# A change to a kernel

A Trainium2 kernel in Tile. Each change is traced through the code before it is run; then its result is given, and at the end why.

## The inputs

From the reference program:

~~~python
kernel_name = 'mk_seq_postln_d4_jaxref_r8_66d21c'
~~~

The reference program's inputs, by name, type and shape:

~~~text
L0_attn_tokens: float32 [8, 256, 128]
L0_attn_norm_w: float32 [128]
L0_attn_a: float32 [16, 64, 64]
L0_attn_b: float32 [16, 8, 64]
L0_attn_c: float32 [16, 64, 8]
L0_attn_skip: float32 [16, 8]
L0_attn_w_out: float32 [128, 128]
L0_attn_b_out: float32 [128]
L0_ffn_router_w: float32 [8, 128]
L0_ffn_w1: float32 [8, 128, 256]
L0_ffn_w2: float32 [8, 256, 128]
L1_attn_latent_queries: float32 [1, 64, 16, 8]
L1_attn_W_k: float32 [128, 128]
L1_attn_W_v: float32 [128, 128]
L1_attn_W_g: float32 [1024, 128]
L1_attn_W_p: float32 [128, 128]
L1_ffn_gate_w: float32 [64, 128]
L1_ffn_gate_bias: float32 [64]
L1_ffn_eg_w: float32 [64, 64, 128]
L1_ffn_eu_w: float32 [64, 64, 128]
L1_ffn_ed_w: float32 [64, 128, 64]
L1_ffn_sg_w: float32 [128, 128]
L1_ffn_su_w: float32 [128, 128]
L1_ffn_sd_w: float32 [128, 128]
L2_attn_Wq: float32 [128, 128]
L2_attn_Wk: float32 [128, 128]
L2_attn_Wv: float32 [128, 256]
L2_attn_Wg: float32 [128, 256]
L2_attn_Wgk: float32 [128, 4]
L2_attn_bgk: float32 [4]
L2_attn_Wo: float32 [256, 128]
L2_attn_gnorm_w: float32 [64]
L2_ffn_router_w: float32 [160, 128]
L2_ffn_expert_bias: float32 [160]
L2_ffn_w_gate: float32 [160, 64, 128]
L2_ffn_w_down: float32 [160, 128, 64]
L2_ffn_w_gate_shared: float32 [64, 128]
L2_ffn_w_down_shared: float32 [128, 64]
L3_attn_ln1_w: float32 [6, 128]
L3_attn_ln1_b: float32 [6, 128]
L3_attn_wq: float32 [6, 128, 128]
L3_attn_wk: float32 [6, 128, 128]
L3_attn_wv: float32 [6, 128, 128]
L3_attn_wo: float32 [6, 128, 128]
L3_attn_bo: float32 [6, 128]
L3_attn_ln2_w: float32 [6, 128]
L3_attn_ln2_b: float32 [6, 128]
L3_attn_w1: float32 [6, 128, 512]
L3_attn_w2: float32 [6, 512, 128]
L3_ffn_router_prob: float32 [4, 256, 4]
L3_ffn_norm_w: float32 [128]
L3_ffn_norm_b: float32 [128]
L3_ffn_q_w: float32 [128, 128]
L3_ffn_q_b: float32 [128]
L3_ffn_k_w: float32 [128, 128]
L3_ffn_k_b: float32 [128]
L3_ffn_v_w: float32 [128, 128]
L3_ffn_v_b: float32 [128]
L3_ffn_o_w: float32 [128, 128]
L3_ffn_o_b: float32 [128]
~~~

## The kernel

This version passes the check below. Parts that the changes do not touch are left out, as marked.

~~~python
from contextlib import ExitStack
import numpy as np
import concourse.bass as bass
import concourse.tile as tile
from concourse import mybir
from concourse.masks import make_identity
from concourse._compat import with_exitstack
F32 = mybir.dt.float32
I32 = mybir.dt.int32
U32 = mybir.dt.uint32
AF = mybir.ActivationFunctionType
ALU = mybir.AluOpType
AX = mybir.AxisListType
P = 128
B, T, D = 8, 256, 128
NT = B * T
NG = 4
GT = NT // NG
HT = NT // 2
TILE, BLOCK = 64, 8
EXPERTS, TOP = 160, 8
NEG = -1.0e30
class Lane:
    def __init__(self, tc, ctx, i):
        self.i = i
        self.small = ctx.enter_context(tc.tile_pool(name=f"small{i}", bufs=3))
        self.ps = ctx.enter_context(tc.tile_pool(name=f"ps_{i}", bufs=2, space=bass.MemoryType.PSUM))
        self.work = None
@with_exitstack
def tile_post_ln_blocks(ctx: ExitStack, tc: tile.TileContext, I, out: bass.AP):
    nc = tc.nc
    V, S, G, PE = nc.vector, nc.scalar, nc.gpsimd, nc.tensor
    const = ctx.enter_context(tc.tile_pool(name="const", bufs=1))
    lanes = [Lane(tc, ctx, i) for i in range(2)]
    norms = [ctx.enter_context(tc.tile_pool(name=f"norm{g}", bufs=2)) for g in range(NG)]
    xs = [ctx.enter_context(tc.tile_pool(name=f"xs{g}", bufs=2)) for g in range(NG)]
    dram = ctx.enter_context(tc.tile_pool(name="dram", bufs=1, space=bass.MemoryType.DRAM))
    def bank(pool):
        return pool.tile([P, 512], F32, tag=pool.name, name=pool.name)
    def quarters(t):
        return t.rearrange("p (a b) -> p a b", b=P)
    def load(pool, key, tag=None):
        ap = I[key]
        t = pool.tile(list(ap.shape), F32, tag=tag or key, name=tag or key)
        nc.sync.dma_start(out=t, in_=ap)
        return t
    def load_row(pool, key):
        n = I[key].shape[1]
        t = pool.tile([P, n], F32, tag=key, name=key)
        nc.sync.dma_start(out=t, in_=I[key].partition_broadcast(P))
        return t
    ident = const.tile([P, P], F32, tag="ident", name="ident")
    make_identity(nc, ident)
    magic = const.tile([P, 16], U32, tag="magic", name="magic")
    V.memset(magic, 0x5F3759E0)
    ones = const.tile([P, 160], F32, tag="ones", name="ones")
    V.memset(ones, 1.0)
    def bc_last(ap, n):
        return ap.unsqueeze(len(ap.shape)).to_broadcast(list(ap.shape) + [n])
    def inv_sqrt(pool, var, n, eps, scale=1.0):
        def t(tag, dt=F32):
            return pool.tile([P, n], dt, tag=f"{tag}{n}", name=tag)
# ... lines 63 to 76 left out
    def normalize(g, dst, src, eps=1e-5):
        st = norms[g].tile([P, 4, 6], F32, tag="bn_st", name="bn_st")
        mv = norms[g].tile([P, 4, 2], F32, tag="bn_mv", name="bn_mv")
# ... lines 80 to 83 left out
        off = norms[g].tile([P, 2], F32, tag="bn_off", name="bn_off")
# ... lines 85 to 93 left out
    def transpose4(src, pool):
        ps = quarters(bank(pool))
        for j in range(4):
            PE.transpose(ps[:, j, :], src[:, j, :], ident)
        return ps
    x, xT = [None] * NG, [None] * NG
    acc = [None] * NG
    def tokens(g, src):
        t = xs[g].tile([P, 4, D], F32, tag="x", name="x")
        normalize(g, t, src)
        return t
    def transposed(ln, g, src):
        t = xtp[g].tile([P, GT], F32, tag="xT", name="xT")
        S.copy(quarters(t), transpose4(src, ln.ps))
        return t
    def mixed(ln, g, src):
        x[g] = tokens(g, src)
        xT[g] = transposed(ln, g, x[g])
    def close(ln, g):
        y = xs[g].tile([P, GT], F32, tag="x", name="y")
        V.tensor_tensor(y, acc[g], xT[g], ALU.add)
        x[g] = tokens(g, transpose4(quarters(y), ln.ps))
        xT[g] = transposed(ln, g, x[g])
    def l0_attn(x):
        TB = 16
        cols = [slice(32 * c, 32 * c + 32) for c in range(4)]
        sides = [slice(0, 64), slice(64, 128)]
        with ExitStack() as es:
            wp = es.enter_context(tc.tile_pool(name="l0w", bufs=1))
            wk = es.enter_context(tc.tile_pool(name="l0k", bufs=2))
# ... lines 124 to 132 left out
            xnT = wp.tile([P, T // 2, 2, B], F32, tag="xnT", name="xnT")
            xd = wp.tile([P, T // 2, 2, 2, B], F32, tag="xd", name="xd")
            outsT = wp.tile([P, B, T], F32, tag="outsT", name="outsT")
            states = []
            for h in range(2):
                states.append([])
                for k in range(2):
                    t = wp.tile([P, TB * 4 * 32 + 8], F32, tag=f"st{h}{k}", name=f"st{h}{k}")
                    (V if h else G).memset(t, 0.0)
                    states[h].append(t)
            for g in range(NG):
                sq = wk.tile([P, 4, D], F32, tag="sq", name="sq")
                G.tensor_tensor(out=sq, in0=x[g], in1=x[g], op=ALU.mult)
                ms = lanes[g % 2].small.tile([P, 4], F32, tag="ms", name="ms")
                V.tensor_reduce(ms, sq, AX.X, ALU.add)
                r = inv_sqrt(norms[g], ms, 4, 1e-4, 1.0 / D)
                xs = wk.tile([P, 4, D], F32, tag="xs", name="xs")
# ... lines 150 to 162 left out
            ps_m = es.enter_context(tc.tile_pool(name="ps_s", bufs=4, space=bass.MemoryType.PSUM))
            HB = TB // 2
            def inputs(n):
# ... lines 166 to 169 left out
                def product(u, h, s, c):
                    return PE.matmul(
                        us[h][sides[c], :, u, s, :, c, :],
                        lhsT=b_sb[:, u, 4 * h + 2 * s + c, :],
                        rhs=xd[:, n // 2 : (n + HB) // 2, u, :, :],
                        start=(u == 0 and s == 0),
                        stop=False,
                        skip_group_check=True,
                    )
# ... lines 179 to 182 left out
                return us, todo
            def outputs(blk):
                st = [states[h][blk % 2][:, : TB * 4 * 32] for h in range(2)]
                st = [t.rearrange("p (t u k e z b) -> p t u k e z b", t=TB // 2, u=2, k=4, e=2, z=2) for t in st]
                pm = bank(lanes[blk % 2].ps)[:, : TB * 2 * B].rearrange(
                    "p (u t e b) -> p u t e b", u=2, t=TB // 2, e=2
                )
                ts = slice(blk * TB // 2, (blk + 1) * TB // 2)
                def product(u, k, q):
                    return PE.matmul(
                        pm[cols[q], u],
                        lhsT=c_sb[:, u, 2 * q + k, :],
                        rhs=st[q // 2][:, :, u, 2 * (q % 2) + k, :, 1, :],
                        start=(u == 0 and k == 0),
                        stop=(u == 1 and k == 1),
                        skip_group_check=True,
                    )
                def finish():
                    for u in range(2):
                        o = outsT[:, :, blk * TB : (blk + 1) * TB].rearrange("p b (t u) -> p t u b", u=2)[:, :, u]
                        V.scalar_tensor_tensor(o, xnT[:, ts, u], skip, pm[:, u, :, 0], ALU.mult, ALU.add)
                        V.tensor_tensor(o, pm[:, u, :, 1], o, ALU.add)
# ... lines 205 to 208 left out
            for f in todo:
                f()
            last = None
            def in_turn(m):
                nonlocal last
                if last is not None:
                    behind(m.ins, last, "steps in turn")
                last = m.ins
            outs, finish, ended = [], None, [[], []]
            prev = [states[h][1][:, (TB - 1) * 128 :] for h in range(2)]
            for n in range(T):
                t, blk = n % TB, n // TB
                if t == 0 and blk:
                    outs, finish = outputs(blk - 1)
                if n % HB == 0:
                    now, ins = us, []
                    if n + HB < T:
                        us, ins = inputs(n + HB)
                for h in range(2):
                    for s in range(2):
                        for c in range(2):
                            k = 2 * s + c
                            in_turn(PE.matmul(
                                now[h][sides[c], n % HB // 2, n % 2, s].rearrange("p e f b -> p (e f b)"),
                                lhsT=a_sb[:, n % 2, 4 * h + k, :],
                                rhs=prev[h][:, 32 * k + 8 * (1 - c) : 32 * k + 8 * (1 - c) + 32],
                                start=False,
                                stop=(n % HB == HB - 1),
                                skip_group_check=True,
                            ))
                    st = states[h][blk % 2]
                    made_by = S.activation(
                        st[:, t * 128 : t * 128 + 128].rearrange("p (k e z b) -> p k e z b", k=4, e=2, z=2)[:, :, :, 1],
                        now[h][:, n % HB // 2, n % 2].rearrange("p s e f b -> p (s e) f b"),
                        AF.Tanh,
                    ).ins
                    if t == 0 and blk > 1:
                        tc.add_manual_dep(
                            made_by, ended[h][blk - 2].name,
                            mybir.DependencyInfo(mybir.DependencyClass.Sync, mybir.DependencyReason.DATA),
                            reason="the buffer's last block is done",
                        )
                    if t == TB - 1:
                        ended[h].append(made_by)
                    prev[h] = st[:, t * 128 : t * 128 + 136]
                    if h == 0:
                        more, ins = ins[:2], ins[2:]
                    else:
                        more, outs = (outs[:4], outs[4:]) if n % 4 == 3 else ([], outs)
                    for f in more:
                        in_turn(f())
                    if finish and not outs:
                        finish()
                        finish = None
            outs, finish = outputs(T // TB - 1)
            for f in outs:
                f()
            finish()
            for g in range(NG):
                xb = wk.tile([P, 4, D], F32, tag="sq", name="xb")
                V.scalar_tensor_tensor(
                    xb, x[g], 2.0, bout.unsqueeze(1).to_broadcast([P, 4, D]), ALU.mult, ALU.add
                )
                ps = quarters(bank(lanes[g % 2].ps))
                for j in range(4):
                    i = 4 * g + j
                    PE.matmul(
                        ps[:, j, :],
                        lhsT=outsT[:, i // 2, (i % 2) * P : (i % 2) * P + P],
                        rhs=woT,
                        start=True,
                        stop=True,
                    )
                V.tensor_tensor(xb, ps, xb, ALU.add)
                mixed(lanes[g % 2], g, xb)
    def experts(half, name, units, func, comb_d, rows, gated=False, shared=None, also=None):
        chunk = 2
        for g in half:
            acc[g] = bank(ps_o)
        todo = []
        def down(w, h, g, begin, end):
            PE.matmul(acc[g], lhsT=w, rhs=h, start=begin, stop=end, skip_group_check=True)
        def run(u, wg, wu, wd, bc, begin, end):
            for i, g in enumerate(half):
                pg = bank(ps_m)
                PE.matmul(pg, lhsT=wg, rhs=xT[g], start=True, stop=True)
                h = mp.tile([P, GT], F32, tag="h", name="h", bufs=4)
                gate = S.activation(h, pg, func).ins
                if wu is not None:
                    pu = bank(ps_m)
                    PE.matmul(pu, lhsT=wu, rhs=xT[g], start=True, stop=True)
                    V.tensor_tensor(h, h, pu, ALU.mult)
                if bc is not None:
                    V.tensor_tensor(h, h, bc[:, i * GT : (i + 1) * GT], ALU.mult)
                if also is not None:
                    also(half[0] // 2, u, i, gate)
                todo.append((wd, h, g, begin, end))
                if len(todo) > 2:
                    down(*todo.pop(0))
        bc, have = None, None
        for u in range(units):
            c = u % chunk
            if c == 0:
                w = []
                for part in ("g", "u", "d") if gated else ("g", "d"):
                    t = mp.tile([P, chunk, P], F32, tag="w" + part, name="w" + part)
                    nc.sync.dma_start(out=t, in_=I[f"{name}_w{part}"][:, u : u + chunk, :])
                    w.append(t)
            if rows(u) != have:
                have = rows(u)
                bc = mp.tile([P, HT], F32, tag="bc", name="bc")
                n = P // len(have)
                for i, e in enumerate(have):
                    nc.sync.dma_start(
                        out=bc[i * n : (i + 1) * n, :], in_=comb_d[e : e + 1, :].partition_broadcast(n)
                    )
            run(
                u, w[0][:, c, :], w[1][:, c, :] if gated else None, w[-1][:, c, :], bc,
                u == 0, u == units - 1 and shared is None,
            )
        if shared is not None:
            run(units, *shared, None, False, True)
        while todo:
            down(*todo.pop(0))
    def l0_experts(half):
        experts(half, "F0", 16, AF.Gelu, comb0[half[0] // 2], lambda u: [u // 2], also=clear)
    def l1_experts(half):
        experts(half, "F1", 32, AF.Silu, comb1[half[0] // 2], lambda u: [2 * u, 2 * u + 1], True, shared1)
    def clear(h, u, i, after):
        n = places // (4 * P)
        at = u * 2 + i
        for b in range(at * n // 32, (at + 1) * n // 32):
            ld = nc.sync.dma_start(
                out=placed[h][b * 4 * P : (b + 1) * 4 * P, :].rearrange("(p c) d -> p c d", c=4),
                in_=zero.unsqueeze(1).to_broadcast([P, 4, D]),
            ).ins
            tc.add_manual_dep(
                ld, after.name, mybir.DependencyInfo(mybir.DependencyClass.Sync, mybir.DependencyReason.DATA),
                reason="behind the scan",
            )
    def to_dram(ln, g, comb_d, cg, n):
        ps = bank(ln.ps)
        for j in range(4):
            PE.transpose(ps[:n, j * P : (j + 1) * P], cg[:, j, :], ident)
        ct = ln.route.tile([P, GT], F32, tag="ct", name="ct")[:n]
        S.copy(ct, ps[:n])
        nc.sync.dma_start(out=comb_d[g // 2][:, (g % 2) * GT : (g % 2 + 1) * GT], in_=ct)
    own_blocks = EXPERTS // BLOCK
    blocks = own_blocks + HT * TOP // TILE // BLOCK
    places = blocks * BLOCK * TILE
    chosen, upto, count, weight = [None] * NG, [None] * NG, [None] * NG, [None] * NG
    row, share, placed_at = [None] * NG, [None] * NG, [None] * NG
    sums = [None] * NG
    placing = [[], []]
    rest = [None]
    tile_of = [None, None]
    def behind(ins, other, why):
        tc.add_manual_dep(
            ins, other.name, mybir.DependencyInfo(mybir.DependencyClass.NoSync, mybir.DependencyReason.DATA), reason=why
        )
    def pause(after):
        for _ in range(3):
            after, last = G.memset(idle, 0.0).ins, after
            behind(after, last, "a rest between transfers")
        rest[0] = after
    def ranks(ln, g, sel, cg, rk, part):
        n = EXPERTS
        chosen[g], weight[g] = sel, cg
        V.tensor_tensor(part[:, 0, :], sel[:, 0, :], sel[:, 1, :], ALU.add)
        for j in range(2):
            V.tensor_tensor(part[:, j + 1, :], part[:, j, :], sel[:, j + 2, :], ALU.add)
        for h in range(2):
            ps = bank(ln.ps)[:, : 2 * n].rearrange("p (a b) -> p a b", b=n)
            PE.matmul(ps, lhsT=upper, rhs=sel[:, 2 * h : 2 * h + 2, :], start=True, stop=False, skip_group_check=True)
            if h == 0:
                PE.matmul(ps[:, 1, :], lhsT=ones[:, :P], rhs=sel[:, 0, :], start=False, stop=True, skip_group_check=True)
            else:
                PE.matmul(ps, lhsT=ones[:, :P], rhs=part[:, :2, :], start=False, stop=True, skip_group_check=True)
            S.copy(rk[:, 2 * h : 2 * h + 2, :], ps)
        pc = bank(ln.ps)[:, :n]
        PE.matmul(pc, lhsT=ones[:, :P], rhs=part[:, 2, :], start=True, stop=True)
        cnt = pp.tile([P, EXPERTS], F32, tag=f"cnt{g % 2}", name="cnt")
        V.tensor_copy(cnt, pc)
        upto[g], count[g] = rk, cnt
    def plan(half):
        n = EXPERTS
        def t(tag, dt=F32):
            return pp.tile([P, n], dt, tag=tag, name=tag)
        c0, c1 = (count[g] for g in half)
        whole, size, end, jump = t("whole", U32), t("size"), t("end"), t("jump")
        V.tensor_tensor(size, c0, c1, ALU.add)
        V.tensor_scalar(size, size, TILE - 1.0, TILE - 1.0, ALU.add, ALU.max)
        V.tensor_copy(whole, size)
        V.tensor_scalar(whole, whole, 0xFFFFFFFF - (TILE - 1), None, ALU.bitwise_and)
        V.tensor_scalar(size, whole, -float(TILE), 0.0, ALU.add, ALU.max)
        V.tensor_tensor_scan(end, ones, size, 0.0, ALU.mult, ALU.add)
        et = pp.tile([P, 1], F32, tag="et", name="et")
        own = t("own_c")
        V.scalar_tensor_tensor(own, end, tile_at, ones, ALU.is_le, ALU.mult, accum_out=et)
        V.tensor_scalar(et, et, n - 1.0, None, ALU.min)
        pe = bank(lanes[0].ps)[:1, :P]
        PE.transpose(pe, et, ident)
        ei = pp.tile([1, P], I32, tag="ei", name="ei", bufs=2)
        V.tensor_copy(ei, pe)
        V.tensor_tensor(end, end, size, ALU.subtract)
        V.scalar_tensor_tensor(jump, end, TILE * (n - 1.0), first_at, ALU.add, ALU.subtract)
        placing[half[0] // 2] = []
        tile_of[half[0] // 2] = ei
        for g, c in zip(half, (None, c0)):
            place(lanes[g % 2], g, c, jump)
    def place(ln, g, before, jump):
        n, k, h = EXPERTS, TOP, g // 2
        at = upto[g]
        if before is not None:
            V.tensor_tensor(at, at, before.unsqueeze(1).to_broadcast([P, 4, n]), ALU.add)
        far = parts(ln, "gw", n)[0]
        V.scalar_tensor_tensor(
            far, at, float(TILE), jump.unsqueeze(1).to_broadcast([P, 4, n]), ALU.is_gt, ALU.mult
        )
        V.tensor_tensor(at, at, first_at.unsqueeze(1).to_broadcast([P, 4, n]), ALU.add)
        V.tensor_tensor(at, at, far, ALU.add)
        V.tensor_tensor(at, at, chosen[g], ALU.mult)
        p8 = ln.pick.tile([P, 4, 8], F32, tag="p8", name="p8")
        for j in range(4):
            V.max(out=p8[:, j, :], in_=at[:, j, :])
        p, q, rw = (ln.pick.tile([P, 4, k], U32, tag=f"pl{i}", name=f"pl{i}") for i in range(3))
        V.tensor_scalar(p, p8[:, :, :k], -1.0, None, ALU.add)
        V.tensor_scalar(rw, p, P - 1, 2, ALU.bitwise_and, ALU.logical_shift_left)
        V.tensor_scalar(q, p, 7, 3, ALU.logical_shift_right, ALU.bitwise_and)
        V.tensor_tensor(rw, rw, q, ALU.bitwise_or)
        V.tensor_scalar(p, p, 0xFFFFFFFF - (TILE * BLOCK - 1), None, ALU.bitwise_and)
        V.tensor_tensor(rw, rw, p, ALU.bitwise_or)
        row[g] = rw
        for j in range(4):
            for c in range(k):
                i = G.indirect_dma_start(
                    placed[h][:, :], bass.IndirectOffsetOnAxis(rw[:, j, c : c + 1], 0), x[g][:, j, :], None
                ).ins
                group = f"place{h}"
                if placing[h]:
                    tc.declare_no_dep(i, group=group, reason="no two tokens have the same row")
                tc.add_to_no_dep_group(group, i)
                placing[h].append(i)
                if rest[0] is not None:
                    behind(i, rest[0], "a rest between transfers")
                pause(i)
        placed_at[g] = at, p8
    def shares(ln, g):
        n, k = EXPERTS, TOP
        at, p8 = placed_at[g]
        w8 = ln.pick.tile([P, 4, 8], F32, tag="w8", name="w8")
        junk = ln.pick.tile([P, n], F32, tag="junk", name="junk", bufs=1)
        for j in range(4):
            for c in range(k):
                V.scalar_tensor_tensor(
                    junk, at[:, j, :], p8[:, j, c : c + 1], weight[g][:, j, :], ALU.is_equal, ALU.mult,
                    accum_out=w8[:, j, c : c + 1],
                )
        share[g] = w8
    def shared(ln, g):
        wg, wd = shared2
        m = wd.shape[0]
        h_ = silu2(ln.pick, m, bank(ln.ps), wg, xT[g])
        py = quarters(bank(ln.ps))
        for j in range(4):
            PE.matmul(py[:, j, :], lhsT=h_[:, j * P : (j + 1) * P], rhs=wd, start=True, stop=True)
        y = xs[g].tile([P, 4, D], F32, tag="x", name="yb")
        V.scalar_tensor_tensor(y, py, 0.5, x[g], ALU.mult, ALU.add)
        sums[g] = y
    def silu2(pool, m, ps, w, src):
        ps = ps[:m]
        PE.matmul(ps, lhsT=w, rhs=src, start=True, stop=True)
        t = pool.tile([P, GT], F32, tag="sh", name="sh", bufs=1)[:m]
        S.activation(t, ps, AF.Tanh, scale=0.5)
        V.scalar_tensor_tensor(t, t, 1.0, ps, ALU.add, ALU.mult)
        return t
    def routed_experts(half):
        hf = half[0] // 2
        n = TILE
        for blk in range(blocks):
            rows = slice(blk * BLOCK * TILE, (blk + 1) * BLOCK * TILE)
            xb = sp.tile([P, 4, D], F32, tag="xb", name="xb")
            ld = nc.sync.dma_start(out=xb, in_=placed[hf][rows, :].rearrange("(p c) d -> p c d", c=4)).ins
            for i in placing[hf]:
                tc.add_manual_dep(
                    ld, i.name, mybir.DependencyInfo(mybir.DependencyClass.Sync, mybir.DependencyReason.DATA),
                    reason="rows of the block",
                )
            w = sp.tile([P, BLOCK * 3 * n], F32, tag="w", name="w")
            if blk < own_blocks:
                es = slice(blk * BLOCK, (blk + 1) * BLOCK)
                wg = w[:, : BLOCK * n].rearrange("p (i c) -> p i c", c=n)
                wd = w[:, BLOCK * n : 2 * BLOCK * n].rearrange("p (i c) -> p i c", c=D)
                nc.sync.dma_start(out=wg, in_=I["F2_wg"][:, es, :])
                nc.sync.dma_start(out=wd, in_=I["F2_wd"][:, es.start // 2 : es.stop // 2, :])
                wd = [wd[i % 2 * n : (i % 2 + 1) * n, i // 2, :] for i in range(BLOCK)]
            else:
                at = (blk - own_blocks) * BLOCK
                es = nc.values_load_multi_w_load_instructions(
                    tile_of[hf][:, at : at + BLOCK], engines=[mybir.EngineType.SP], min_val=0, max_val=EXPERTS - 1,
                    skip_runtime_bounds_check_because="the numbers are held between 0 and the last expert",
                )[1]
                wg = w.rearrange("p (i c) -> p i c", c=3 * n)
                for i, e in enumerate(es):
                    nc.sync.dma_start(
                        out=wg[:, i, :], in_=I["F2_w"][bass.ds(e, 1), :, :].rearrange("e p c -> p (e c)")
                    )
                wd = [wg[i % 2 * n : (i % 2 + 1) * n, i, n:] for i in range(BLOCK)]
            xg = sp.tile([P, GT], F32, tag="xg", name="xg")
            V.tensor_copy(quarters(xg), transpose4(xb, ps_m))
            pg = bank(ps_m)[:, : GT // 2]
            pt = pg.rearrange("p (a b) -> p a b", b=n)
            for i in range(BLOCK):
                PE.matmul(
                    pt[i % 2 * n : (i % 2 + 1) * n, i // 2, :],
                    lhsT=wg[:, i, :n], rhs=xg[:, i * n : (i + 1) * n], start=True, stop=True,
                )
            h = xg[:, : GT // 2]
            S.activation(h, pg, AF.Tanh, scale=0.5)
            V.scalar_tensor_tensor(h, h, 1.0, pg, ALU.add, ALU.mult)
            h = h.rearrange("p (a b) -> p a b", b=n)
            po = quarters(bank(ps_o))
            for i in range(BLOCK):
                k = slice(i % 2 * n, (i % 2 + 1) * n)
                PE.matmul(po[k, i // 2, :], lhsT=h[k, i // 2, :], rhs=wd[i], start=True, stop=True)
            ob = sp.tile([P, 4, D], F32, tag="ob", name="ob")
            S.copy(ob, po)
            S.dma_start(out=made[hf][rows, :].rearrange("(p c) d -> p c d", c=4), in_=ob)
    def gather(ln, g):
        y = sums[g]
        for j in range(4):
            got = gp.tile([P, 8, D], F32, tag="got", name="got")
            for c in range(TOP):
                i = G.indirect_dma_start(
                    got[:, c, :], None, made[g // 2][:, :], bass.IndirectOffsetOnAxis(row[g][:, j, c : c + 1], 0)
                ).ins
                behind(i, rest[0], "a rest between transfers")
                pause(i)
            for c in range(TOP):
                V.scalar_tensor_tensor(
                    y[:, j, :], got[:, c, :], share[g][:, j, c : c + 1], y[:, j, :], ALU.mult, ALU.add
                )
        x[g] = tokens(g, y)
    def top_k(ln, dst, vals, work, n, k):
        m8 = ln.small.tile([P, 8], F32, tag="m8", name="m8")
        w2 = ln.pick.tile([P, 168], F32, tag="m_rep", name="m_rep", bufs=2)[:, : n + 8 - k]
        V.max(out=m8, in_=work)
        if k < 8:
            V.memset(m8[:, k:], NEG)
        V.match_replace(out=w2, in_to_replace=m8, in_values=work, imm_value=2.0 * NEG)
        V.tensor_tensor(dst, vals, w2[:, :n], ALU.not_equal)
        return m8
    def logits_of(ln, g, w, n):
        ps = bank(ln.ps)[:, : 4 * n].rearrange("p (a b) -> p a b", b=n)
        for j in range(4):
            PE.matmul(ps[:, j, :], lhsT=xT[g][:, j * P : (j + 1) * P], rhs=w, start=True, stop=True)
        return ps
    def route_tile(ln, n, tag):
        return ln.route.tile([P, 264], F32, tag=tag, name=tag)[:, : 4 * n].rearrange("p (a b) -> p a b", b=n)
    def parts(ln, tag, *sizes):
        t = ln.work.tile([P, sum(4 * n for n in sizes)], F32, tag=tag, name=tag)
        at, out = 0, []
        for n in sizes:
            out.append(t[:, at : at + 4 * n].rearrange("p (a b) -> p a b", b=n))
            at += 4 * n
        return out
    def divide(ln, sel, n, eps, scale):
        sm = ln.small.tile([P, 4], F32, tag="sm", name="sm")
        V.tensor_reduce(sm, sel, AX.X, ALU.add)
        if eps:
            V.tensor_scalar(sm, sm, eps, None, ALU.add)
        V.reciprocal(sm, sm)
        if scale != 1.0:
            V.tensor_scalar(sm, sm, scale, None, ALU.mult)
        V.tensor_tensor(sel, sel, bc_last(sm, n), ALU.mult)
    def l0_route(ln, g):
        lg, sel, ex = route_tile(ln, 14, "r1"), route_tile(ln, 8, "r2"), route_tile(ln, 8, "r3")
        ps = logits_of(ln, g, router0, 8)
        V.memset(lg[:, :, 8:], NEG)
        V.tensor_copy(lg[:, :, :8], ps)
        for j in range(4):
            m8 = top_k(ln, sel[:, j, :], lg[:, j, :8], lg[:, j, :], 8, 2)
            V.tensor_scalar(ex[:, j, :], lg[:, j, :8], m8[:, 0:1], None, ALU.subtract)
        S.activation(ex, ex, AF.Exp)
        V.tensor_tensor(ex, ex, sel, ALU.mult)
        divide(ln, ex, 8, 0.0, 1.0)
        to_dram(ln, g, comb0, ex, 8)
    def l1_route(ln, g):
        sc, ms, sel = route_tile(ln, 64, "r1"), route_tile(ln, 66, "r2"), route_tile(ln, 64, "r3")
        S.activation(sc, logits_of(ln, g, router1, 64), AF.Sigmoid)
        V.tensor_tensor(sc, sc, bias1.unsqueeze(1).to_broadcast([P, 4, 64]), ALU.add)
        gs = ln.small.tile([P, 4, 12], F32, tag="gs", name="gs")
        V.memset(gs[:, :, 8:], NEG)
        V.tensor_reduce(gs[:, :, :8], sc.rearrange("p a (g e) -> p a g e", e=8), AX.X, ALU.max)
        gm = ln.small.tile([P, 4, 8], F32, tag="gm", name="gm")
        for j in range(4):
            top_k(ln, gm[:, j, :], gs[:, j, :8], gs[:, j, :], 8, 4)
        V.memset(ms[:, :, 64:], NEG)
        for j in range(4):
            V.tensor_tensor(
                ms[:, j, :64].rearrange("p (g e) -> p g e", e=8),
                sc[:, j, :].rearrange("p (g e) -> p g e", e=8),
                bc_last(gm[:, j, :], 8),
                ALU.mult,
            )
            top_k(ln, sel[:, j, :], ms[:, j, :64], ms[:, j, :], 64, 6)
        V.tensor_tensor(sel, sel, ms[:, :, :64], ALU.mult)
        divide(ln, sel, 64, 1e-8, 1.0)
        to_dram(ln, g, comb1, sel, 64)
    def l2_route(ln, g):
        pr, sel, rk = parts(ln, "zb", 160, 160, 160)
        for h in range(2):
            ps = bank(ln.ps)[:, :320].rearrange("p (a b) -> p a b", b=160)
            for j in range(2):
                i = 2 * h + j
                PE.matmul(
                    ps[:, j, :], lhsT=xT[g][:, i * P : (i + 1) * P], rhs=router2, start=True, stop=True
                )
            V.tensor_tensor(
                pr[:, 2 * h : 2 * h + 2, :], ps, bias2.unsqueeze(1).to_broadcast([P, 2, 160]), ALU.add
            )
        S.activation(pr, pr, AF.Sigmoid)
        for j in range(4):
            top_k(ln, sel[:, j, :], pr[:, j, :], pr[:, j, :], 160, 8)
        V.tensor_tensor(pr, sel, pr, ALU.mult)
        divide(ln, pr, 160, 1e-9, 1.25)
        ranks(ln, g, sel, pr, rk, parts(ln, "vs", 160)[0])
        shared(ln, g)
    def l1_attn(es):
        H, L = 16, 64
        sc = 1.0 / np.sqrt(8.0)
        wp = es.enter_context(tc.tile_pool(name="a1w", bufs=1))
        for ln in lanes:
            ln.work = es.enter_context(tc.tile_pool(name=f"a1k{ln.i}", bufs=1))
        wkT, wksT, wvT, wgT, wpT, qblk = (
            load(wp, "A1_" + k) for k in ("wk", "wks", "wv", "wg", "wp", "q")
        )
        cos, sin, cmask, bmask = (load(wp, "A1_" + k) for k in ("cos", "sin", "cmask", "bmask"))
        def run(ln, g):
            wk = ln.work
            kT = wk.tile([P, 4, L], F32, tag="kT", name="kT")
            vs = wk.tile([P, 2, D], F32, tag="vs", name="vs")
            pT = wk.tile([P, 2, 8, P], F32, tag="pT", name="pT")
            xa = wk.tile([P, 4, L], F32, tag="xa", name="xa")
            S.copy(xa, quarters(xT[g])[:, :, :L])
            pk, pr = (bank(ln.ps)[:, : 4 * L].rearrange("p (a b) -> p a b", b=L) for _ in range(2))
            PE.matmul(pk, lhsT=wkT, rhs=xa, start=True, stop=True)
            PE.matmul(pr, lhsT=wksT, rhs=xa, start=True, stop=True)
            t = wk.tile([P, 4, L], F32, tag="rope", name="rope")
# ... lines 658 to 669 left out
            for jj in range(4):
# ... lines 671 to 674 left out
                s = wk.tile([P, 8, L], F32, tag="s", name="s", bufs=2)
# ... lines 676 to 678 left out
                m = ln.small.tile([P, 8], F32, tag="m", name="m")
# ... lines 680 to 682 left out
                z = ln.small.tile([P, 8], F32, tag="z", name="z")
# ... lines 684 to 691 left out
            xb = wk.tile([P, 4, D], F32, tag="s", bufs=2, name="xb")
            wT = wk.tile([P, GT], F32, tag="s", bufs=2, name="wT")
            for b in range(2):
                at = wk.tile([P, 8, D], F32, tag="at", name="at")
# ... lines 696 to 700 left out
                gT = wk.tile([P, 8, T], F32, tag="gT", name="gT")
                for h in range(2):
                    i = 2 * b + h
                    gs = wk.tile([P, H, L], F32, tag="gs", name="gs", bufs=2)
                    m = ln.small.tile([P, H], F32, tag="gm", name="gm")
# ... lines 706 to 715 left out
                    z = ln.small.tile([P, H], F32, tag="gz", name="gz")
# ... lines 717 to 734 left out
    def l2_attn(es):
        H, DK, DV = 4, 32, 64
        wp = es.enter_context(tc.tile_pool(name="a2w", bufs=1))
        for ln in lanes:
            ln.work = es.enter_context(tc.tile_pool(name=f"a2k{ln.i}", bufs=1))
# ... lines 740 to 743 left out
        def run(ln, g):
            wk, small = ln.work, ln.small
            qT = wk.tile([P, GT], F32, tag="qT", name="qT")
            kT = wk.tile([P, GT], F32, tag="kT", name="kT")
            z = small.tile([P, 4, H], F32, tag="z", name="z")
# ... lines 749 to 751 left out
            e = small.tile([P, 4, H], F32, tag="e", name="e")
            S.activation(e, z, AF.Abs)
            S.activation(e, e, AF.Exp, scale=-1.0)
            S.activation(e, e, AF.Ln, bias=1.0)
            V.tensor_scalar(z, z, 0.0, None, ALU.min)
            V.tensor_tensor(z, z, e, ALU.subtract)
            V.tensor_scalar(z, z, 1.0 / 16.0, None, ALU.mult)
            zb = wk.tile([P, 4, H, P], F32, tag="zb", name="zb")
# ... lines 760 to 765 left out
            ncum = small.tile([P, 4, H], F32, tag="ncum", name="ncum")
# ... lines 767 to 771 left out
            vs = wk.tile([P, 4, H * DV], F32, tag="vs", name="vs")
            gw = wk.tile([P, 4, H, DV], F32, tag="gw", name="gw")
# ... lines 774 to 780 left out
            xb = wk.tile([P, 4, D], F32, tag="xb", name="xb")
            oTs = []
            for b in range(2):
                c0, c1 = b * T, b * T + P
                decs = []
                for h in range(H):
# ... lines 787 to 789 left out
                    dec = wk.tile([P, 3 * P], F32, tag="dec", name="dec", bufs=5)
# ... lines 791 to 801 left out
                    V.tensor_tensor(dec, dec, ps[:, : 3 * P], ALU.mult)
                    decs.append(dec)
                po = bank(ln.ps)
                for h, dec in enumerate(decs):
# ... lines 806 to 810 left out
                o = wk.tile([P, 8, DV], F32, tag="o", name="o", bufs=2)
                po = po.rearrange("p (a d) -> p a d", d=DV)
                S.activation(o, po, AF.Square)
                ms = small.tile([P, 8], F32, tag="ms", name="ms")
# ... lines 815 to 818 left out
                oT = wk.tile([P, 4, P], F32, tag="oT", name="oT", bufs=2)
                S.copy(oT, transpose4(o.rearrange("p (k h) d -> p k (h d)", h=2), ln.ps))
                oTs.append(oT)
            py = quarters(bank(ln.ps))
            for b in range(2):
# ... lines 824 to 832 left out
    def l3_attn(es):
        H, DH, DEPTH = 8, 16, 6
        wp = es.enter_context(tc.tile_pool(name="a3w", bufs=1))
# ... lines 836 to 839 left out
        def normed(ln, g, src, k, i):
            zn = ln.work.tile([P, 4, D], F32, tag="zn", name="zn")
            normalize(g, zn, src)
            t = ln.work.tile([P, GT], F32, tag="nT", name="nT")
            S.activation(
                quarters(t), transpose4(zn, ln.ps), AF.Identity,
                bias=lnp[k + "_b"][:, i : i + 1], scale=lnp[k + "_w"][:, i : i + 1],
            )
            return t
        def layer(ln, g, y, i, wqv, wkk, wo, w1, w2):
            wk, small = ln.work, ln.small
            nT = normed(ln, g, y, "ln1", i)
            qs = wk.tile([P, 4 * H, DH], F32, tag="qs", name="qs")
            vs = wk.tile([P, 4, D], F32, tag="vs", name="vs")
            for hf in range(2):
# ... lines 855 to 860 left out
                m = small.tile([P, 2 * H], F32, tag="qm", name="qm")
# ... lines 862 to 865 left out
            z = small.tile([P, 4 * H], F32, tag="qz", name="qz")
# ... lines 867 to 871 left out
            ek = wk.tile([P, 2, T], F32, tag="ek", name="ek")
            nm = small.tile([P, 2], F32, tag="nm", name="nm")
            kz = small.tile([P, 2], F32, tag="kz", name="kz")
# ... lines 875 to 881 left out
            ks = wk.tile([P, 4, D], F32, tag="ks", name="ks")
            S.copy(ks, transpose4(ek.rearrange("p b (t c) -> p (b t) c", c=P), ln.ps))
            qT = wk.tile([P, GT], F32, tag="qT", name="qT")
            S.copy(quarters(qT), transpose4(qs.rearrange("p (j h) d -> p j (h d)", h=H), ln.ps))
            pc = quarters(bank(ln.ps))
            cx = wk.tile([P, 2, D], F32, tag="cx", name="cx")
# ... lines 888 to 900 left out
            aT = wk.tile([P, GT], F32, tag="zn", name="aT")
# ... lines 902 to 905 left out
            y1 = wk.tile([P, 4, D], F32, tag="y1", name="y1")
# ... lines 907 to 909 left out
            hT = wk.tile([P, 4, GT], F32, tag="hT", name="hT")
# ... lines 911 to 922 left out
            y2 = wk.tile([P, 4, D], F32, tag="y2", name="y2")
            V.tensor_tensor(y2, po, y1, ALU.add)
            return y2
        def run(half):
            for g in half:
                lanes[g].work = es.enter_context(tc.tile_pool(name=f"a3k{g}", bufs=1))
            return lambda: layers(half)
        def layers(half):
            y = {g: x[g] for g in half}
            for i in range(DEPTH):
                for g in half:
                    y[g] = layer(lanes[g], g, y[g], i, *w[i])
            for g in half:
                ln = lanes[g]
                xb = ln.work.tile([P, 4, D], F32, tag="zn", name="xb")
                V.tensor_tensor(xb, y[g], x[g], ALU.add)
                x[g] = tokens(g, xb)
        return run
    def l3_ffn(es):
        H, DH, SEG = 8, 16, 64
        width = [D >> e for e in range(4)]
        sc = D**-0.5
        wp = es.enter_context(tc.tile_pool(name="f3w", bufs=1))
# ... lines 946 to 949 left out
        for ln in lanes[:2]:
            ln.vals = wp.tile([P, 4, H, 32], F32, tag=f"vs{ln.i}", name=f"vs{ln.i}")
            G.memset(ln.vals, 1.0)
            ln.maxima = wp.tile([P, 2, 2, 2, 4, 32], F32, tag=f"mx{ln.i}", name=f"mx{ln.i}")
            G.memset(ln.maxima, 0.0)
            lanes[ln.i + 2].vals, lanes[ln.i + 2].maxima = ln.vals, ln.maxima
        ob = wp.tile([P, 2, D], F32, tag="ob", name="ob")
# ... lines 957 to 962 left out
        def run(ln, g, banks):
            wk = ln.work
            turn = [0]
            def score():
                turn[0] += 1
                return bank(banks[turn[0] % len(banks)])
            zn = wk.tile([P, 4, D], F32, tag="zn", name="zn")
            normalize(g, zn, x[g])
            nT = wk.tile([P, GT], F32, tag="nT", name="nT")
            S.activation(quarters(nT), transpose4(zn, ln.ps), AF.Identity, bias=nb, scale=nw)
            nT = nT.rearrange("p (b e c) -> p b e c", b=2, e=4)
            qk = wk.tile([P, 2, 2, GT], F32, tag="hT", name="qk")
# ... lines 975 to 998 left out
            at = wk.tile([P, 4, D], F32, tag="qs", name="at")
# ... lines 1000 to 1011 left out
            for b in range(2):
# ... lines 1013 to 1017 left out
                oT = wk.tile([P, 2, T], F32, tag="ek", name="oT")
                for r in range(2):
# ... lines 1020 to 1025 left out
                    for j in range(4):
                        ex = wk.tile([P, 2, T], F32, tag=("vs", "ks", "qT", "y2")[j], name="ex")
                        S.activation(ex, ps[j], AF.Exp, scale=sc)
                        exps.append(ex)
                    po = bank(ln.ps)[:, :T]
                    for t in range(2):
# ... lines 1032 to 1039 left out
                z = ln.small.tile([P, 2, 2, 4], F32, tag="qz", name="z")
# ... lines 1041 to 1046 left out
            aT = wk.tile([P, 4, P], F32, tag="nT", name="aT")
            S.copy(aT, transpose4(at, ln.ps))
            py = quarters(bank(ln.ps))
            xb = wk.tile([P, 4, D], F32, tag="y1", name="xb")
            for t in range(2):
# ... lines 1052 to 1057 left out
                for s in range(2):
                    m, sp = width[2 * t + s], slice(s * SEG, (s + 1) * SEG)
                    for b in range(2):
                        PE.matmul(pyt[sp, b, :m], lhsT=aT[:m, 2 * b + t, sp], rhs=wo[:m, :m], start=True, stop=True)
                    V.tensor_tensor(xbt[sp, :, :m], pyt[sp, :, :m], xbt[sp, :, :m], ALU.add)
            xn = tokens(g, xb)
            nc.sync.dma_start(out=out[g * GT : (g + 1) * GT, :].rearrange("(j p) d -> p j d", p=P), in_=xn)
        return run
    first, second = (0, 1), (2, 3)
    def stage(run, route, half):
        for g in half:
            ln = lanes[g % 2]
            close(ln, g)
            run(ln, g)
            route(ln, g)
    def gathers(half):
        for g in half:
            gather(lanes[g % 2], g)
    with ExitStack() as moe:
        mw = moe.enter_context(tc.tile_pool(name="moe_s", bufs=1, side="right"))
        pp = moe.enter_context(tc.tile_pool(name="plan", bufs=1, side="right"))
        xtp = [moe.enter_context(tc.tile_pool(name=f"xtp{g}", bufs=1, side="right")) for g in range(NG)]
        for ln in lanes:
            ln.pick = moe.enter_context(tc.tile_pool(name=f"pick{ln.i}", bufs=2, side="right"))
        first_at = mw.tile([P, EXPERTS], F32, tag="first_at", name="first_at")
        G.iota(first_at, pattern=[[TILE, EXPERTS]], base=0, channel_multiplier=0, allow_small_or_imprecise_dtypes=True)
        comb0 = [dram.tile([8, HT], F32, tag=f"comb0{h}", name=f"comb0{h}") for h in range(2)]
        comb1 = [dram.tile([64, HT], F32, tag=f"comb1{h}", name=f"comb1{h}") for h in range(2)]
        idle = mw.tile([P, 176], F32, tag="idle", name="idle")
        x0 = []
        with ExitStack() as es:
            xp = es.enter_context(tc.tile_pool(name="x0", bufs=NG))
            for g in range(NG):
                x0.append(xp.tile([P, 4, D], F32, tag="x0", name="x0"))
# ... lines 1092 to 1099 left out
            zero = mw.tile([P, D], F32, tag="zero", name="zero")
            V.memset(zero, 0.0)
            l0_attn(x0)
        placed = [dram.tile([places, D], F32, tag=f"placed{h}", name=f"placed{h}") for h in range(2)]
        made = [dram.tile([places, D], F32, tag=f"made{h}", name=f"made{h}") for h in range(2)]
        ps_m, ps_o = (
            moe.enter_context(tc.tile_pool(name=k, bufs=2, space=bass.MemoryType.PSUM)) for k in ("ps_m", "ps_o")
        )
        sp = moe.enter_context(tc.tile_pool(name="sp", bufs=2, side="right"))
        gp = moe.enter_context(tc.tile_pool(name="got", bufs=2, side="right"))
        es = moe.enter_context(ExitStack())
        with ExitStack() as dense:
            mp = dense.enter_context(tc.tile_pool(name="moe", bufs=2, side="right"))
            for ln in lanes:
                ln.route = dense.enter_context(tc.tile_pool(name=f"route{ln.i}", bufs=1, side="right"))
# ... lines 1115 to 1140 left out
    lanes += [Lane(tc, ctx, i) for i in (2, 3)]
    last = l3_ffn(ctx)
    run()
    for g in first:
        last(lanes[g], g, [lanes[0].ps, lanes[1].ps])
    layers(second)()
    for g in second:
        last(lanes[g], g, [lanes[g].ps, lanes[g % 2].ps])
def _layout(d):
    a = {k: np.asarray(v) for k, v in d.items()}
# ... lines 1151 to 1175 left out
    def rows_of(w):
        return w.reshape(-1, P, w.shape[-1]).transpose(1, 0, 2)
# ... lines 1178 to 1206 left out
    o["F2_w"] = np.concatenate([w, np.tile(d, (1, 2, 1))], 2)
# ... lines 1208 to 1216 left out
    o["A2_gnorm"] = np.tile(a["L2_attn_gnorm_w"], 2).reshape(P, 1)
# ... lines 1218 to 1230 left out
    def spread(w):
        z = np.zeros(w.shape[:-1] + (2, 4, 32), w.dtype)
        z[..., :16] = w.reshape(w.shape[:-1] + (2, 4, 16))
        return z.reshape(w.shape[:-1] + (2, P))
# ... lines 1235 to 1242 left out
def kernel(**inputs):
# ... lines 1244 to 1248 left out
    for name, a in _layout(inputs).items():
        arrays[f"in_{name}_dram"] = a
        args[name] = nc.dram_tensor(
            f"in_{name}_dram", a.shape, mybir.dt.from_np(a.dtype), kind="ExternalInput"
        ).ap()
    out = nc.dram_tensor("out_0_dram", (NT, D), F32, kind="ExternalOutput").ap()
# ... lines 1255 to 1259 left out
~~~

## The check

Each version is built for the chip and then run in the instruction-level simulator with its race detector on. The run must end, and the outputs must be finite and agree with the reference within bounds. A version can fail by a data race, a semaphore race, a deadlock, NaN or inf, wrong values, a read of memory that it has not written, or a refusal by the build. The simulator fills memory that was never written with NaN and refuses most reads of bytes that still belong to an earlier tile. Tile gives a tile its slot at its first write; tiles of one tag take their slots in the order in which the code first writes them, while other ready work may be reordered; a deadlock over slots is found when the kernel is built.

## Change 1, to the kernel above

~~~diff
--- before.py
+++ after.py
@@ -362,6 +362,7 @@
     placing = [[], []]
     rest = [None]
     tile_of = [None, None]
+    weights2 = []
     def behind(ins, other, why):
         tc.add_manual_dep(
             ins, other.name, mybir.DependencyInfo(mybir.DependencyClass.NoSync, mybir.DependencyReason.DATA), reason=why
@@ -405,7 +406,6 @@
         et = pp.tile([P, 1], F32, tag="et", name="et")
         own = t("own_c")
         V.scalar_tensor_tensor(own, end, tile_at, ones, ALU.is_le, ALU.mult, accum_out=et)
-        V.tensor_scalar(et, et, n - 1.0, None, ALU.min)
         pe = bank(lanes[0].ps)[:1, :P]
         PE.transpose(pe, et, ident)
         ei = pp.tile([1, P], I32, tag="ei", name="ei", bufs=2)
@@ -485,6 +485,10 @@
     def routed_experts(half):
         hf = half[0] // 2
         n = TILE
+        if not weights2:
+            for i in range(2):
+                weights2.append(sp.tile([P, BLOCK * 3 * n], F32, tag=f"w{i}", name="w", bufs=1))
+                G.memset(weights2[i], 0.0)
         for blk in range(blocks):
             rows = slice(blk * BLOCK * TILE, (blk + 1) * BLOCK * TILE)
             xb = sp.tile([P, 4, D], F32, tag="xb", name="xb")
@@ -494,7 +498,7 @@
                     ld, i.name, mybir.DependencyInfo(mybir.DependencyClass.Sync, mybir.DependencyReason.DATA),
                     reason="rows of the block",
                 )
-            w = sp.tile([P, BLOCK * 3 * n], F32, tag="w", name="w")
+            w = weights2[blk % 2]
             if blk < own_blocks:
                 es = slice(blk * BLOCK, (blk + 1) * BLOCK)
                 wg = w[:, : BLOCK * n].rearrange("p (i c) -> p i c", c=n)
@@ -506,12 +510,13 @@
                 at = (blk - own_blocks) * BLOCK
                 es = nc.values_load_multi_w_load_instructions(
                     tile_of[hf][:, at : at + BLOCK], engines=[mybir.EngineType.SP], min_val=0, max_val=EXPERTS - 1,
-                    skip_runtime_bounds_check_because="the numbers are held between 0 and the last expert",
+                    skip_runtime_bounds_check_because="one past the last expert skips the transfer",
                 )[1]
                 wg = w.rearrange("p (i c) -> p i c", c=3 * n)
                 for i, e in enumerate(es):
                     nc.sync.dma_start(
-                        out=wg[:, i, :], in_=I["F2_w"][bass.ds(e, 1), :, :].rearrange("e p c -> p (e c)")
+                        out=wg[:, i, :], in_=I["F2_w"][bass.ds(e, 1), :, :].rearrange("e p c -> p (e c)"),
+                        bounds_check="skip_entire_dma",
                     )
                 wd = [wg[i % 2 * n : (i % 2 + 1) * n, i, n:] for i in range(BLOCK)]
             xg = sp.tile([P, GT], F32, tag="xg", name="xg")
~~~

### Trace

**Step 1. The hunks.**
- Hunk 1: adds the Python list `weights2`; no instruction.
- Hunk 2: removes `V.tensor_scalar(et, et, n - 1.0, None, ALU.min)` in `plan`; touches `et`, the PSUM row `pe`, and `ei` (I32, tag `ei`).
- Hunk 3: on the first call of `routed_experts`, two tiles [128, 1536] F32 in pool `sp`, tags `w0` and `w1`, `bufs=1`, each with a `G.memset` to 0.0.
- Hunk 4: `w = weights2[blk % 2]` replaces a fresh tile of tag `w` per block.
- Hunk 5: the text of `skip_runtime_bounds_check_because` changes, `max_val=EXPERTS - 1` stays, and the weight DMAs from `I["F2_w"][bass.ds(e, 1), :, :]` gain `bounds_check="skip_entire_dma"`.

**Step 2. Constants.** HT = 1024. `own_blocks` = 160 / 8 = 20. `blocks` = 20 + 1024·8/64/8 = 36. `places` = 36·512 = 18432. Blocks 20 to 35 are overflow blocks, with `at` = 0, 8, …, 120, so 128 entries of `ei`, matching its shape [1, 128].

**Step 3. Range of `et` without the clamp.** `size` is count + 63, rounded down to a multiple of 64, minus 64, floored at 0: the rows beyond each expert's own tile. A count of 51 gives 114, then 64, then 0. A count of 70 gives 133, then 128, then 64. `end` is the running sum. `own = (end <= tile_at) * ones` is summed into `et`, so `et` lies in 0 to 160. The line that builds `tile_at` is left out; it serves as a per-partition scalar, and partition p becomes entry p of `ei`. Read as the start row 64p of overflow tile p, it gives `et[p]` = 160 exactly when the total overflow `end[159]` is at most 64p. The value 160 is exact in F32 and in the I32 copy.

**Step 4. Does 160 occur?** A half has 8192 choices. An expert with count c has overflow ceil(c/64) − 1 tiles, which is below c/64 for c > 0, so the total is below 128 tiles. Entry 127 therefore always holds 160, and every entry past the last used tile does too. Index 160 is one past the last row of `F2_w`, and it arises in both halves on every input.

**Step 5. Is the out-of-range source read?** The run-time check on the loaded value stays off through `skip_runtime_bounds_check_because`. At build time `max_val` = 159 keeps `bass.ds(e, 1)` inside 160 rows. At run time e = 160 puts the source beyond the tensor, provided `F2_w` has 160 rows; its layout is partly left out, but the old clamp to 159 and `max_val` agree with that. The new argument `bounds_check="skip_entire_dma"` names this case and drops the transfer. How the builder lowers the argument, and whether a dropped DMA still posts its full completion count of 16, the Trainium skill does not say. The printed line closes the access. What remains open is a refusal, or a wait that is never met, from behaviour that is not printed.

**Step 6. What does a skipped slice hold?** `wg[:, i, :]` is columns 192i to 192i+191 of `w`. Own blocks write `w[:, :512]` and `w[:, 512:1024]`; columns 1024 to 1535 are written by no own block.
- Block 0 uses `w0`: columns 0 to 1023 are loaded, and only those are read.
- Block 1 does the same on `w1`.
- Block 20 uses `w0`, i = 0 to 7. If i = 6 is skipped, the matmuls read columns 1152 to 1215 as `wg[:, 6, :64]` and 1216 to 1343 as `wd[6]`. Those bytes hold the 0.0 of `G.memset(weights2[i], 0.0)`, or weights from an earlier overflow block. If i = 0 is skipped, the bytes are weights left by block 18.
- Block 35 uses `w1`, and i = 7 is skipped for certain; columns 1344 to 1535 hold zero or older weights.

The memset covers all 128 partitions and 1536 columns, under the same tile that is read later. No slot changes hands, since each tile lives through both halves. Every read meets written, finite bytes of its own tile.

**Step 7. Can stale weights reach the output?** A skipped entry p has `end[159]` ≤ 64p. In `place`, an overflow token of rank r > 64 lands at r + `first_at` + `jump` − 1 = r − 1 + start + 64·159, that is 10240 + start + (r − 65). This lies below 10240 + `end[e]`, so inside used tiles only. The bit shuffle into `rw` keeps the block by the mask on `TILE * BLOCK - 1`, and sends position p to partition p mod 128, c = (p >> 7) & 3; after the transpose, column p of `xg` is position p, so tile i is columns 64i to 64i+63. The rows of unused tiles keep the zeros from `clear`. With `xg` zero and finite weights, `pg` = 0, tanh gives 0, `h` = (0 + 1)·0 = 0 and `po` = 0. `gather` reads `made` only at `row[g]`, none of which lie in those tiles. For used tiles `et` ≤ 159, where the old clamp changed nothing, so their weights are the same as before.

**Step 8. Ordering on the persistent tiles.** Block 22's DMAs overwrite `w0`, which block 20's matmuls read. Both accesses name one tile, and Tile tracks write-after-read from the access history, so the DMA waits on those matmuls. The memset against block 0's two DMAs is write-after-write on one tile, across GpSimd and the SP queue, and gets a semaphore likewise. The eight DMAs of one block write disjoint column ranges. Between block 18 (ranges 0 to 511 and 512 to 1023) and block 20 (ranges of 192) the regions overlap and are tracked as such. In the second half, block 0 overwrites `w0` after block 34's readers of the first half. No access here is exempted by `declare_no_dep`.

**Step 9. The removed instruction and its neighbours.** Previously VectorE wrote `et` through `accum_out`, clamped it, and TensorE read it. Now `PE.transpose(pe, et, ident)` depends directly on the `accum_out` write. The removed instruction already read that write as a tracked output on `et`, and `w8` in `shares` is written the same way; the cross-engine wait attaches to that instruction.

**Step 10. The memsets and deadlock.** They read nothing and write fresh slots, SBUF only, which GpSimd may write. Their neighbours on GpSimd are indirect DMAs and the `idle` memsets on other tiles, so no data passes between Q7 cores. Block 0's weight DMA waits on a memset, and the memset waits only on space for pool `sp`, which is created before the stages run. No cycle forms. The tiles are released after their last accesses.

**Step 11. Space.** Before: tag `w`, 2 × 1536 × 4 = 12288 bytes per partition. After: `w0` and `w1`, 6144 bytes each, again 12288. PSUM is untouched.

**Step 12. Weighing.** No fault follows from the printed lines. The riskiest new access is the DMA from `F2_w` at index 160, which is certain to occur and is closed by `bounds_check="skip_entire_dma"`. Next is the matmul read of a skipped slice, closed by `G.memset(weights2[i], 0.0)` and the persistent tiles. The residual risks, in the order they would be met, are a refusal of the argument at build, an out-of-bounds report at 160 against `max_val` 159, and a missing completion count for a dropped DMA. The forecast is a pass.

Verdict before the run: it passes the check (chance of passing: 72 in 100).

### Result

The version passed the check.

## Why change 1 passed

A near version read memory that it had not written, or went out of bounds:

~~~text
RuntimeError: Attempt to read data for sbuf tensor w_10620 (id: 1180) accessed memory that's potentially conflicting with
  - w_10504 (line 496, id: 1172)
~~~

From that version to this one:

~~~diff
--- before.py
+++ after.py
@@ -363,4 +363,5 @@
     rest = [None]
     tile_of = [None, None]
+    weights2 = []
     def behind(ins, other, why):
         tc.add_manual_dep(
@@ -485,4 +486,8 @@
         hf = half[0] // 2
         n = TILE
+        if not weights2:
+            for i in range(2):
+                weights2.append(sp.tile([P, BLOCK * 3 * n], F32, tag=f"w{i}", name="w", bufs=1))
+                G.memset(weights2[i], 0.0)
         for blk in range(blocks):
             rows = slice(blk * BLOCK * TILE, (blk + 1) * BLOCK * TILE)
@@ -494,5 +499,5 @@
                     reason="rows of the block",
                 )
-            w = sp.tile([P, BLOCK * 3 * n], F32, tag="w", name="w")
+            w = weights2[blk % 2]
             if blk < own_blocks:
                 es = slice(blk * BLOCK, (blk + 1) * BLOCK)
@@ -506,5 +511,5 @@
                 es = nc.values_load_multi_w_load_instructions(
                     tile_of[hf][:, at : at + BLOCK], engines=[mybir.EngineType.SP], min_val=0, max_val=EXPERTS - 1,
-                    skip_runtime_bounds_check_because="a count of experts; one past the last one skips the transfer",
+                    skip_runtime_bounds_check_because="one past the last expert skips the transfer",
                 )[1]
                 wg = w.rearrange("p (i c) -> p i c", c=3 * n)
~~~

With the clamp `V.tensor_scalar(et, et, n - 1.0, None, ALU.min)` gone, unused overflow tiles get index 160, and `bounds_check="skip_entire_dma"` drops their weight transfer. The matmuls on `wg[:, i, :n]` and `wd[i]` still run, so they read slices of `w` that no DMA of that block wrote.

The deciding rule comes from the check and the message: most reads of bytes that still belong to an earlier tile are refused. The near version kept `w = sp.tile([P, BLOCK * 3 * n], F32, tag="w", name="w")` per block, two slots in rotation. A skipped slice of `w_10620` then still belonged to `w_10504`, likely the tile two blocks earlier in that slot. In the original kernel the clamp made every transfer happen, so each slice was written under its own tile.

Here `w = weights2[blk % 2]` keeps two tiles for both halves, so old bytes are the tile's own. `G.memset(weights2[i], 0.0)` covers columns 1024 to 1535, which own blocks never load; persistence without the memset was not run. Stale weights meet the zero rows from `clear`, and `gather` reads no row of an unused tile. Completion of a skipped DMA on the chip: not run.

The trace in hindsight. Step 6 decided it: each skipped slice is read under a tile that lives through both halves and was set to zero in full. Step 3 rested on the left-out line for `tile_at`, guessing 64p; Step 5 on the partly left-out layout of `F2_w` and on the unprinted lowering of `bounds_check="skip_entire_dma"`; Step 10 on left-out lines for the order of the stages. The result settles Step 12's three doubts for the build and the simulator: the argument is accepted, index 160 against `max_val` 159 raises no report, and no wait hangs on a dropped DMA. The near version's message shows that transfers are in fact skipped.

To carry over. When a change lets a DMA be skipped at run time, check that every later read of its destination meets bytes already written under that same tile. A fresh tile per loop trip that only this DMA writes fails this; a tile that outlives the loop and is first written in full meets it.
